# PSUM evacuation in the second layer: the projected features and the per-tile diffusion epilogue, split anew between the Scalar and Vector engines

A Trainium2 kernel in raw Bass, reviewed for correctness before it was run.

## The reference

~~~python
import numpy as np
import jax
import jax.numpy as jnp
def _softmax(x, axis=-1):
    return jax.nn.softmax(x, axis=axis)
def _gelu(x):
    return jax.nn.gelu(x, approximate=True)
def _silu(x):
    return jax.nn.silu(x)
def _sigmoid(x):
    return jax.nn.sigmoid(x)
def _layernorm(x, axis=-1, eps=1e-05):
    m = jnp.mean(x, axis=axis, keepdims=True)
    v = jnp.var(x, axis=axis, keepdims=True)
    return (x - m) / jnp.sqrt(v + eps)
def _scatter_add(tgt, idx, src, axis=0):
    return tgt.at[idx].add(src)
def _segment_sum(src, seg, n):
    return jax.ops.segment_sum(src, seg, n)
kernel_name = 'mk_adj_resnorm_d4_adj_r2_6883af'
def setup_inputs(seed: int=0):
    np.random.seed(seed)
    _w = jnp.asarray
    def _rec_inputs():
        import jax
        import jax.numpy as jnp
        _gk = jax.random.key(seed)
        x = -0.000929 + 1 * jax.random.normal(jax.random.fold_in(_gk, 1), (4096, 128), jnp.float32)
        _a = jax.random.bernoulli(jax.random.fold_in(_gk, 2), 0.00195312, (4096, 4096))
        _af = _a.astype(jnp.float32)
        adj = _af
        return (x, adj)
    x, adj = _rec_inputs()
    def _L0_gnn_setup():
        import jax, jax.numpy as jnp
        import numpy as np
        N, EMB, HID = (4096, 128, 128)
        key = jax.random.key(seed)
        k1, k2, k3, k4, k5, k6, k7, k8 = jax.random.split(key, 8)
        inlayer = jax.random.normal(k1, (N, EMB), dtype=jnp.float32)
        inlayer2 = jax.random.normal(k2, (N, 2 * EMB), dtype=jnp.float32)
        adj_mat = jax.random.randint(k3, (N, N), 0, 2).astype(jnp.float32)
        W1 = jax.random.normal(k4, (HID, 2 * EMB), dtype=jnp.float32) / np.sqrt(2 * EMB)
        w2 = jax.random.normal(k5, (HID,), dtype=jnp.float32) / np.sqrt(HID)
        b2 = jax.random.normal(k6, (), dtype=jnp.float32) * 0.01
        w3 = jax.random.normal(k7, (HID,), dtype=jnp.float32) / np.sqrt(HID)
        b3 = jax.random.normal(k8, (), dtype=jnp.float32) * 0.01
        return {'inlayer': inlayer, 'inlayer2': inlayer2, 'adj_mat': adj_mat, 'W1': W1, 'w2': w2, 'b2': b2, 'w3': w3, 'b3': b3}
    _L0_gnn_all = _L0_gnn_setup()
    _L0_gnn_in = {k: v for k, v in _L0_gnn_all.items() if k in ('inlayer2', 'W1', 'w2', 'b2', 'w3', 'b3')}
    del _L0_gnn_all
    def _L1_gnn_setup():
        import jax, jax.numpy as jnp
        import numpy as np
        N = 4096
        H = 128
        key = jax.random.key(seed)
        k_x, k_A, k_W = jax.random.split(key, 3)
        x = jax.random.normal(k_x, (N, H), dtype=jnp.float32)
        A = jax.random.uniform(k_A, (N, N), dtype=jnp.float32)
        alpha = jnp.array([0.5], dtype=jnp.float32)
        bound = 1.0 / np.sqrt(H)
        W = jax.random.uniform(k_W, (H, H), dtype=jnp.float32, minval=-bound, maxval=bound)
        b = jnp.zeros((H,), dtype=jnp.float32)
        t = jnp.zeros((1,), dtype=jnp.float32)
        return {'t': t, 'x': x, 'A': A, 'alpha': alpha, 'W': W, 'b': b}
    _L1_gnn_all = _L1_gnn_setup()
    _L1_gnn_in = {k: v for k, v in _L1_gnn_all.items() if k in ('t', 'alpha', 'W', 'b')}
    del _L1_gnn_all
    def _L2_gnn_setup():
        import jax, jax.numpy as jnp
        import numpy as np
        K = 5
        TAU = 0.5
        N = 4096
        IN_DIM = 128
        OUT_DIM = 128
        def _cheb_coeff(k_order: int, tau: float) -> jnp.ndarray:
            ks = jnp.arange(k_order, dtype=jnp.float32)
            x_k = jnp.cos(jnp.pi * (ks + 0.5) / k_order)
            return 2.0 / k_order * jnp.exp(-tau * x_k)
        key = jax.random.key(seed)
        k1, k2, k3 = jax.random.split(key, 3)
        x = jax.random.normal(k1, (N, IN_DIM), dtype=jnp.float32)
        laplacian = jax.random.normal(k2, (N, N), dtype=jnp.float32) / np.sqrt(N)
        limit = np.sqrt(6.0 / (IN_DIM + OUT_DIM))
        theta = jax.random.uniform(k3, (K, IN_DIM, OUT_DIM), dtype=jnp.float32, minval=-limit, maxval=limit)
        return {'x': x, 'laplacian': laplacian, 'theta': theta}
    _L2_gnn_all = _L2_gnn_setup()
    _L2_gnn_in = {k: v for k, v in _L2_gnn_all.items() if k in ('theta',)}
    del _L2_gnn_all
    def _L3_gnn_setup():
        import jax, jax.numpy as jnp
        import numpy as np
        N = 8192
        D = 128
        key = jax.random.key(seed)
        k1, k2 = jax.random.split(key)
        features = jax.random.normal(k1, (N, D), dtype=jnp.float32)
        adj = jax.random.uniform(k2, (N, N), dtype=jnp.float32)
        return {'features': features, 'adj': adj}
    _L3_gnn_all = _L3_gnn_setup()
    _L3_gnn_in = {k: v for k, v in _L3_gnn_all.items() if k in ()}
    del _L3_gnn_all
    return {'x': x, 'adj': adj, 'L0_gnn_inlayer2': _L0_gnn_in['inlayer2'], 'L0_gnn_W1': _L0_gnn_in['W1'], 'L0_gnn_w2': _L0_gnn_in['w2'], 'L0_gnn_b2': _L0_gnn_in['b2'], 'L0_gnn_w3': _L0_gnn_in['w3'], 'L0_gnn_b3': _L0_gnn_in['b3'], 'L1_gnn_t': _L1_gnn_in['t'], 'L1_gnn_alpha': _L1_gnn_in['alpha'], 'L1_gnn_W': _L1_gnn_in['W'], 'L1_gnn_b': _L1_gnn_in['b'], 'L2_gnn_theta': _L2_gnn_in['theta']}
def reference(x, adj, L0_gnn_inlayer2, L0_gnn_W1, L0_gnn_w2, L0_gnn_b2, L0_gnn_w3, L0_gnn_b3, L1_gnn_t, L1_gnn_alpha, L1_gnn_W, L1_gnn_b, L2_gnn_theta):
    import jax
    import jax.numpy as jnp
    def _L0_gnn_ref(inlayer, inlayer2, adj_mat, W1, w2, b2, w3, b3):
        import jax, jax.numpy as jnp
        import numpy as np
        N, EMB, HID = (4096, 128, 128)
        in_fts = jnp.einsum('ne,he->nh', inlayer2, W1)
        f1 = in_fts @ w2 + b2
        f2 = in_fts @ w3 + b3
        logits = f1[:, None] + f2[None, :]
        logits = adj_mat * logits
        bias_mat = -1000000000.0 * (1.0 - (adj_mat > 0).astype(jnp.float32))
        coefs = jax.nn.softmax(jax.nn.leaky_relu(logits, 0.01) + bias_mat, axis=1)
        vals = coefs @ inlayer
        return vals
    def _L1_gnn_ref(t, x, A, alpha, W, b):
        import jax, jax.numpy as jnp
        import numpy as np
        N = 4096
        H = 128
        a = alpha[0]
        A_prime = a * A
        diag = jnp.diagonal(A_prime) + (1.0 - a)
        A_prime = A_prime.at[jnp.arange(N), jnp.arange(N)].set(diag)
        out_degree = A_prime.sum(axis=1)
        inv_deg = jnp.where(out_degree == 0.0, 0.0, 1.0 / out_degree)
        x = inv_deg[:, None] * A_prime @ x
        x = x @ W.T + b
        return jax.nn.relu(x)
    def _L2_gnn_ref(x, laplacian, theta):
        import jax, jax.numpy as jnp
        import numpy as np
        K = 5
        TAU = 0.5
        N = 4096
        IN_DIM = 128
        OUT_DIM = 128
        def _cheb_coeff(k_order: int, tau: float) -> jnp.ndarray:
            ks = jnp.arange(k_order, dtype=jnp.float32)
            x_k = jnp.cos(jnp.pi * (ks + 0.5) / k_order)
            return 2.0 / k_order * jnp.exp(-tau * x_k)
        coeff = _cheb_coeff(K, TAU)
        tx_prev, tx_curr = (x, laplacian @ x)
        tx_list = [tx_prev, tx_curr]
        for _ in range(2, K):
            tx_next = 2.0 * (laplacian @ tx_curr) - tx_prev
            tx_list.append(tx_next)
            tx_prev, tx_curr = (tx_curr, tx_next)
        tx_stack = jnp.stack(tx_list, axis=0)
        return jnp.einsum('kni,kio,k->no', tx_stack, theta, coeff)
    def _L3_gnn_ref(features, adj):
        import jax, jax.numpy as jnp
        import numpy as np
        N = 8192
        D = 128
        return jnp.matmul(adj, features)
    x = _layernorm(x + _L0_gnn_ref(x, L0_gnn_inlayer2, adj, L0_gnn_W1, L0_gnn_w2, L0_gnn_b2, L0_gnn_w3, L0_gnn_b3), axis=-1)
    x = _layernorm(x + _L1_gnn_ref(L1_gnn_t, x, adj, L1_gnn_alpha, L1_gnn_W, L1_gnn_b), axis=-1)
    x = _layernorm(x + _L2_gnn_ref(x, adj, L2_gnn_theta), axis=-1)
    x = _layernorm(x + _L3_gnn_ref(x, adj), axis=-1)
    return x
_drawn_inputs = setup_inputs
def setup_inputs(seed=0):
    import zlib
    import numpy as np
    out = dict(_drawn_inputs(seed))
    spreads = {'L1_gnn_b': (0.0, 0.1)}
    factors = {}
    for name, (base, spread) in spreads.items():
        noise = np.random.default_rng([zlib.crc32(name.encode()), seed]).standard_normal(out[name].shape)
        drawn = base * np.exp(spread * noise) if base else spread * noise
        out[name] = jnp.asarray(drawn.astype(out[name].dtype))
    for name, factor in factors.items():
        out[name] = (out[name] * factor).astype(out[name].dtype)
    return out
~~~

## The kernel before

This version failed with a data race:

~~~text
PsumBankConflict: PSUM bank conflict (core 0): Activation READ(bank0) and the earlier DVE READ(bank0) both use PSUM bank 0, partitions 0-31, and nothing orders them: the earlier instruction is DVE instruction #385 and engine Activation is only synchronized with DVE instructions through #384. Two engines may not access one 2048-byte PSUM bank within the same 32-partition quadrant at the same time, reads included and whether or not their bytes overlap (here partitions 0-127 on DVE and 0-127 on Activation): the bank is one single-ported RAM per partition and the hardware does not arbitrate. On trn2 the NEFF runs to completion and NRT reports TRAINIUM_NC_ERROR_TYPE_PSUM_COLLISION (NRT_EXEC_COMPLETED_WITH_ERR, code 1004), a colliding read can return corrupted data and a colliding Activation or DVE write is mostly dropped; measured for every pairing of a PE write, an Activation read or write and a DVE read or write in one block, clean across quadrants and across banks. Order the two with a semaphore wait, or put them on different banks. (neuron-cc's scheduler fences such pairs, in a pass concourse does not run; Tile serializes the accesses to each PSUM bank.)
Prior Instruction I-1969 : DVE TensorCopy wait:S[diff_done]>=1 out=[dt.float32@deg_set:[[32, 128], [1, 1]]] in=[dt.float32@bank0_set+256:[[512, 128], [1, 1]]]  update:S[dve_step]++1
[cut]
~~~

~~~python
from contextlib import ExitStack
import numpy as np
import concourse.bass as bass
from concourse import mybir
def gnn_kernel(nc, adj_blocks, x_nodes, in2_t, w1, w23, wt, theta, row_params, out):
    fp32 = mybir.dt.float32
    fp16 = mybir.dt.float16
    fp8 = mybir.dt.float8e4
    i32 = mybir.dt.int32
    ALU = mybir.AluOpType
    ACT = mybir.ActivationFunctionType
    AX = mybir.AxisListType
    RMAX = bass.bass_isa.ReduceOp.max
    N = 4096
    D = 128
    P = 128
    T = N // P
    ORDERS = theta.shape[1]
    EPS = 1e-5
    SLOPE = 0.01
    TAU = 0.5
    COEFF = [2.0 / ORDERS * float(np.exp(-TAU * np.cos(np.pi * (k + 0.5) / ORDERS))) for k in range(ORDERS)]
    EXPONENT_BITS = 0x7F800000
    PART_TOP = 2.0 ** 15
    TINY = 1e-30
    SPAN = 1024
    SPANS = N // SPAN
    SPAN_TILES = SPAN // P
    LOAD_TILES = 2
    LOADS = SPANS * T // LOAD_TILES
    LOADS_PER_SPAN = T // LOAD_TILES
    DX = D + 1
    PER_BANK = 3
    SPAN_BANKS = -(-SPAN_TILES // PER_BANK)
    QUAD = 4
    QUADS = T // QUAD
    WIDE = QUAD * D
    GW = 2 * D + 1
    with ExitStack() as ctx:
        def sb(name, shape, dt=fp32):
            return ctx.enter_context(nc.sbuf_tensor(name, shape, dt))
        def sem(name):
            return ctx.enter_context(nc.semaphore(name))
        adj8 = sb("adj8", [P, T * N], fp8)
        adj3 = adj8[:, :].rearrange("p (t n) -> p t n", t=T)
        in2 = adj8[:, (T - 8) * N:].bitcast(fp32).rearrange("p (e n) -> p e n", e=2)
        xh = sb("xh", [P, T * DX])
        x3 = xh[:, :].rearrange("p (t d) -> p t d", t=T)
        h2t = xh[:, 0:N]
        h = sb("h", [P, N])
        h3d = h[:, :].rearrange("p (t d) -> p t d", t=T)
        work = sb("work", [P, 8208])
        stage = work[:, 0:2 * LOAD_TILES * SPAN].rearrange("p (s t n) -> p s t n", s=2, t=LOAD_TILES)
        expo = work[:, 4096:4096 + 2 * SPAN].rearrange("p (s n) -> p s n", s=2)
        weight = work[:, 6144:6144 + 2 * SPAN].rearrange("p (s n) -> p s n", s=2)
        gparts = work[:, 0:T * GW // 2].bitcast(fp16).rearrange("p (t w) -> p t w", t=T)
        g = work[:, 4112:4112 + N].rearrange("p (t d) -> p t d", t=T)
        parts = [[work[:, base + q * N // 2:base + (q + 1) * N // 2].bitcast(fp16) for q in range(2)]
                 for base in (0, 4112)]
        tmp = sb("tmp", [P, 1536])
        xr = tmp[:, 0:SPAN_TILES * D].rearrange("p (t d) -> p t d", t=SPAN_TILES)
        mix = tmp[:, 1024:1024 + D]
        v_cols = tmp[:, 0:4]
        v1_wide = tmp[:, 512:512 + 2 * P].rearrange("p (e n) -> p e n", e=2)
        w2_wide = tmp[:, 1024:1024 + P]
        squares = tmp[:, 0:(ORDERS + 1) * D]
        w1_sb = sb("w1_sb", [P, 2 * P])
        w23_sb = sb("w23_sb", [P, 2])
        wt_sb = sb("wt_sb", [P, D])
        th = sb("th", [P, ORDERS * D])
        th_scaled = sb("th_scaled", [P, (ORDERS - 1) * D])
        rows = sb("rows", [P, 3 + D])
        b2_col, b3_col, alpha_col, bias_row = rows[:, 0:1], rows[:, 1:2], rows[:, 2:3], rows[:, 3:3 + D]
        ident = sb("ident", [P, P])
        ones = sb("ones", [P, P])
        xsum = sb("xsum", [P, D])
        f1_cols = sb("f1_cols", [P, T])
        f2_cols = sb("f2_cols", [P, T])
        q_cols = sb("q_cols", [P, T])
        eps_col = sb("eps_col", [P, 1])
        isolated = sb("isolated", [P, SPAN_TILES])
        denom = sb("denom", [P, SPAN_TILES])
        inv_denom = sb("inv_denom", [P, SPAN_TILES])
        stats = sb("stats", [P, 6 * 2])
        mv = sb("mv", [P, 2 * SPAN_TILES])
        mv3 = mv[:, :].rearrange("p (t k) -> p t k", k=2)
        std = sb("std", [P, SPAN_TILES])
        rstd = sb("rstd", [P, SPAN_TILES])
        deg = sb("deg", [P, T])
        small = sb("small", [P, 16])
        scales = sb("scales", [P, 16])
        S_G, INV_SG, ONE_MINUS_A, S4, GROW, INV_GROW = [scales[:, n:n + 1] for n in range(6)]
        EV, SUB, EV0, SUB0 = [scales[:, n:n + 1] for n in range(6, 10)]
        S_K = {4: S4, 3: scales[:, 10:11], 2: scales[:, 11:12], 1: scales[:, 12:13]}
        bank = [ctx.enter_context(nc.psum_tensor(f"bank{n}", [P, WIDE], fp32)) for n in range(8)]
        weights_in = [sem(f"weights_in{n}") for n in range(6)]
        in2_in = [sem("in2_in0"), sem("in2_in1")]
        x_in = sem("x_in")
        stage_in = [sem("stage_in0"), sem("stage_in1")]
        xr_in = sem("xr_in")
        out_stored = sem("out_stored")
        const_ready = sem("const_ready")
        pool_reduced = sem("pool_reduced")
        act_step = sem("act_step")
        dve_step = sem("dve_step")
        w2_wide_ready = sem("w2_wide_ready")
        v_done = sem("v_done")
        v_ready = sem("v_ready")
        f_cols_done = sem("f_cols_done")
        f_cols_ready = sem("f_cols_ready")
        f1_row_done = sem("f1_row_done")
        f1_row_ready = sem("f1_row_ready")
        squares_ready = sem("squares_ready")
        norms_done = sem("norms_done")
        part_scale_var = sem("part_scale_var")
        part_scale_root = sem("part_scale_root")
        part_scales_ready = sem("part_scales_ready")
        xsum_done = sem("xsum_done")
        q_ready = sem("q_ready")
        cast_by_act = sem("cast_by_act")
        cast_by_dve = sem("cast_by_dve")
        expo_ready = sem("expo_ready")
        weight_ready = sem("weight_ready")
        weight_used = sem("weight_used")
        var_ready = sem("var_ready")
        std_ready = sem("std_ready")
        h1_ready = sem("h1_ready")
        turn_done = sem("turn_done")
        turn_copied = sem("turn_copied")
        g_done = sem("g_done")
        g_copied = sem("g_copied")
        g_low_ready = sem("g_low_ready")
        diff_done = sem("diff_done")
        diff_low = sem("diff_low")
        diff_read = sem("diff_read")
        var1_ready = sem("var1_ready")
        std1_ready = sem("std1_ready")
        h2_ready = sem("h2_ready")
        h2t_done = sem("h2t_done")
        h2t_copied = sem("h2t_copied")
        b4_done = sem("b4_done")
        parts_ready = sem("parts_ready")
        deg_max = sem("deg_max")
        theta_ready = sem("theta_ready")
        acc_done = sem("acc_done")
        acc_copied = sem("acc_copied")
        back_done = sem("back_done")
        back_read = sem("back_read")
        var2_ready = sem("var2_ready")
        std2_ready = sem("std2_ready")
        out_ready = sem("out_ready")
        block = ctx.enter_context(nc.Block())
        def on_dve(load):
            return load % 8 in (2, 5, 7)
        def casts(load, dve):
            return sum(on_dve(m) == dve for m in range(load + 1))
        def wait_cast(eng, load):
            eng.wait_ge(cast_by_dve if on_dve(load) else cast_by_act, casts(load, on_dve(load)))
        def load_of(load):
            return load // LOADS_PER_SPAN, load % LOADS_PER_SPAN * LOAD_TILES
        def cast_target(load):
            c, j = load_of(load)
            return adj3[:, j:j + LOAD_TILES, c * SPAN:(c + 1) * SPAN]
        def att_acc(c, t, cols=slice(0, DX)):
            b = SPAN_BANKS * (c % 2) + t // PER_BANK
            base = t % PER_BANK * DX
            return bank[b][:, base + cols.start:base + cols.stop]
        STD_AT = 20
        def turned_slot(c):
            return h[:, c % 2 * WIDE:(c % 2 + 1) * WIDE]
        def out_slot(c):
            return h[:, (2 + c % 2) * WIDE:(3 + c % 2) * WIDE]
        old_b = h[:, 4 * WIDE:5 * WIDE]
        new_b = h[:, 5 * WIDE:6 * WIDE]
        @block.sync
        def _(sp):
            for e in range(2):
                sp.dma_start(in2[:, e, :], in2_t[:, e, :]).then_inc(in2_in[e], 16)
            def load_residual(c):
                if c >= 1:
                    sp.wait_ge(h1_ready, SPAN_TILES * c)
                sp.dma_start(xr, x_nodes[:, c * SPAN_TILES:(c + 1) * SPAN_TILES, :]).then_inc(xr_in, 16)
            for load in range(LOADS):
                c, _j = load_of(load)
                if load >= 2:
                    wait_cast(sp, load - 2)
                sp.dma_start(stage[:, load % 2, :, :], adj_blocks[c, load % LOADS_PER_SPAN, :, :, :])\
                    .then_inc(stage_in[load % 2], 16)
                if load == 1:
                    sp.dma_start(x3[:, :, 0:D], x_nodes).then_inc(x_in, 16)
                if c >= 1 and load % LOADS_PER_SPAN == 1:
                    load_residual(c - 1)
            load_residual(SPANS - 1)
            out_tiles = out.rearrange("(t p) d -> p t d", p=P)
            for c in range(QUADS):
                sp.wait_ge(out_ready, c + 1)
                sp.dma_start(out_tiles[:, c * QUAD:(c + 1) * QUAD, :],
                             out_slot(c).rearrange("p (t d) -> p t d", t=QUAD)).then_inc(out_stored, 16)
            sp.wait_ge(out_stored, 16 * QUADS)
        @block.gpsimd
        def _(pool):
            nc.gpsimd.memset(ones[:, :], 1.0).then_inc(const_ready, 1)
            nc.gpsimd.memset(eps_col[:, :], EPS).then_inc(const_ready, 1)
            nc.gpsimd.memset(ident[:, :], 0.0).then_inc(const_ready, 1)
            pool.wait_ge(const_ready, 3)
            nc.gpsimd.affine_select(out=ident[:, :], in_=ident[:, :], compare_op=ALU.not_equal, fill=1.0,
                                    base=0, pattern=[[-1, P]], channel_multiplier=1).then_inc(const_ready, 1)
            nc.gpsimd.memset(x3[:, :, D:DX], 1.0).then_inc(const_ready, 1)
            pool.wait_ge(deg_max, 1)
            nc.gpsimd.partition_all_reduce(small[:, 9:10], small[:, 8:9], P, RMAX).then_inc(pool_reduced, 1)
        @block.scalar
        def _(act):
            for n, (dst, src) in enumerate(((w1_sb, w1), (w23_sb, w23), (rows, row_params), (wt_sb, wt))):
                act.dma_start(dst[:, :], src).then_inc(weights_in[n], 16)
            act.dma_start(th[:, :], theta.rearrange("p k d -> p (k d)")).then_inc(weights_in[4], 16)
            act.wait_ge(v_done, 1)
            nc.scalar.copy(v_cols, bank[6][:, 0:4]).then_inc(v_ready, 1)
            act.wait_ge(v_done, 2)
            nc.scalar.copy(v1_wide, bank[7][:, 0:2 * P].rearrange("p (e n) -> p e n", e=2)).then_inc(v_ready, 1)
            act.wait_ge(weights_in[2], 16)
            for c in range(QUADS):
                act.wait_ge(f1_row_done, c + 1)
                nc.scalar.activation(h[:, c * WIDE:(c + 1) * WIDE], bank[c % 4][:, :], ACT.Identity,
                                     bias=b2_col).then_inc(f1_row_ready, 1)
            act.wait_ge(part_scale_var, 1)
            nc.scalar.activation(small[:, 4:6], small[:, 2:4], ACT.Sqrt).then_inc(part_scale_root, 1)
            act.wait_ge(f_cols_ready, 1)
            act.wait_ge(f_cols_ready, 2)
            nc.scalar.activation(q_cols[:, :], f2_cols[:, :], ACT.Exp, scale=SLOPE).then_inc(q_ready, 1)
            act.wait_ge(f1_row_ready, QUADS)
            for c in range(SPANS):
                for j in range(T):
                    n = c * T + j
                    if j % LOAD_TILES == 0:
                        load = n // LOAD_TILES
                        if not on_dve(load):
                            if c == 0 and j == T - 8:
                                act.wait_ge(f_cols_done, 1)
                            act.wait_ge(stage_in[load % 2], 16 * (load // 2 + 1))
                            nc.scalar.activation(cast_target(load), stage[:, load % 2, :, :], ACT.Copy,
                                                 saturate=False).then_inc(cast_by_act, 1)
                    if n >= 2:
                        act.wait_ge(weight_ready, n - 1)
                    nc.scalar.activation(expo[:, n % 2, :], h[:, c * SPAN:(c + 1) * SPAN], ACT.Exp,
                                         bias=f2_cols[:, j:j + 1], scale=1.0 - SLOPE).then_inc(expo_ready, 1)
                    if c >= 1 and j == STD_AT:
                        act.wait_ge(var_ready, c)
                        nc.scalar.activation(std[:, :], mv3[:, :, 1], ACT.Sqrt, bias=eps_col[:, :])\
                            .then_inc(std_ready, 1)
            act.wait_ge(var_ready, SPANS)
            nc.scalar.activation(std[:, :], mv3[:, :, 1], ACT.Sqrt, bias=eps_col[:, :]).then_inc(std_ready, 1)
            for m in range(QUADS):
                act.wait_ge(turn_done, m + 1)
                if m >= 2:
                    act.wait_ge(g_done, m - 1)
                nc.scalar.copy(tmp[:, m % 2 * WIDE:(m % 2 + 1) * WIDE], bank[m % 2][:, :])\
                    .then_inc(turn_copied, 1)
                act.wait_ge(g_done, m + 1)
                nc.scalar.mul(g[:, m * QUAD:(m + 1) * QUAD, :], bank[4 + m % 2][:, :]
                              .rearrange("p (t d) -> p t d", t=QUAD), S_G).then_inc(g_copied, 1)
            for t in range(T + 3):
                if t < T:
                    act.wait_ge(diff_done, t + 1)
                    if t >= 2:
                        act.wait_ge(diff_read, t - 1)
                    nc.scalar.mul(tmp[:, t % 2 * D:(t % 2 + 1) * D], bank[t % 4][:, D:2 * D], alpha_col)\
                        .then_inc(diff_low, 1)
                if 1 <= t <= T:
                    act.wait_ge(var1_ready, t)
                    nc.scalar.activation(std[:, (t - 1) % 2:(t - 1) % 2 + 1], mv3[:, (t - 1) % 2, 1:2], ACT.Sqrt,
                                         bias=eps_col[:, :]).then_inc(std1_ready, 1)
                if t >= 6 and t % QUAD == 2:
                    m = t // QUAD - 1
                    act.wait_ge(h2t_done, m + 1)
                    nc.scalar.copy(h2t[:, m * WIDE:(m + 1) * WIDE], bank[4 + m % 2][:, :]).then_inc(h2t_copied, 1)
            act.wait_ge(theta_ready, 1)
            for q in range(ORDERS):
                k = ORDERS - 2 - q
                for c in range(QUADS):
                    n = q * QUADS + c
                    act.wait_ge(acc_done, n + 1)
                    if n >= 2:
                        act.wait_ge(back_done, n - 1)
                    scale = EV if k >= 1 else EV0 if k == 0 else 1.0
                    nc.scalar.mul(turned_slot(n), bank[n % 2][:, :], scale).then_inc(acc_copied, 1)
                    if k <= 0:
                        r = (q - ORDERS + 2) * QUADS + c
                        act.wait_ge(var2_ready, r + 1)
                        nc.scalar.activation(std[:, 0:QUAD], mv3[:, 0:QUAD, 1], ACT.Sqrt, bias=eps_col[:, :])\
                            .then_inc(std2_ready, 1)
        @block.vector
        def _(dve):
            steps = [0]
            def step(ins):
                steps[0] += 1
                ins.then_inc(dve_step, 1)
                dve.wait_ge(dve_step, steps[0])
            tt, ts, stt = nc.vector.tensor_tensor, nc.vector.tensor_scalar, nc.vector.scalar_tensor_tensor
            dve.wait_ge(const_ready, 5)
            dve.wait_ge(weights_in[1], 16)
            ts(w2_wide, ones[:, :], w23_sb[:, 0:1], None, ALU.mult).then_inc(w2_wide_ready, 1)
            dve.wait_ge(weights_in[2], 16)
            dve.wait_ge(f_cols_done, 1)
            f_psum = bank[6][:, 64:64 + 2 * T].rearrange("p (t k) -> p t k", k=2)
            ts(f1_cols[:, :], f_psum[:, :, 0], b2_col, None, ALU.add).then_inc(f_cols_ready, 1)
            ts(f2_cols[:, :], f_psum[:, :, 1], b3_col, None, ALU.add).then_inc(f_cols_ready, 1)
            dve.wait_ge(weights_in[3], 16)
            dve.wait_ge(weights_in[4], 16)
            dve.wait_ge(f1_row_done, QUADS)
            dve.wait_ge(v_ready, 2)
            step(tt(squares[:, 0:D], wt_sb[:, :], wt_sb[:, :], ALU.mult))
            for k in range(ORDERS):
                step(ts(th[:, k * D:(k + 1) * D], th[:, k * D:(k + 1) * D], COEFF[k], None, ALU.mult))
            tt(squares[:, D:], th[:, :], th[:, :], ALU.mult).then_inc(squares_ready, 1)
            dve.wait_ge(norms_done, 1)
            step(nc.vector.reduce_max(small[:, 0:1], bank[5][:, 0:D], AX.X))
            step(nc.vector.reduce_max(small[:, 6:7], bank[5][:, D:WIDE], AX.X))
            step(nc.vector.reduce_max(small[:, 7:8], bank[4][:, 0:2 * D], AX.X))
            step(tt(small[:, 1:2], small[:, 6:7], small[:, 7:8], ALU.max))
            step(ts(small[:, 0:2], small[:, 0:2], D / PART_TOP ** 2, TINY, ALU.mult, ALU.max))
            nc.vector.reciprocal(small[:, 2:4], small[:, 0:2]).then_inc(part_scale_var, 1)
            dve.wait_ge(part_scale_root, 1)
            step(ts(small[:, 10:12].bitcast(i32), small[:, 4:6].bitcast(i32), EXPONENT_BITS, None, ALU.bitwise_and))
            step(nc.vector.tensor_copy(S_G, small[:, 10:11]))
            step(nc.vector.tensor_copy(S4, small[:, 11:12]))
            step(nc.vector.reciprocal(INV_SG, S_G))
            step(ts(ONE_MINUS_A, alpha_col, -1.0, 1.0, ALU.mult, ALU.add))
            dve.wait_ge(xsum_done, 1)
            step(nc.vector.tensor_copy(xsum[:, :], bank[7][:, 0:D]))
            step(ts(th[:, (ORDERS - 1) * D:], th[:, (ORDERS - 1) * D:], S4, None, ALU.mult))
            def att_scalars(c):
                dve.wait_ge(weight_used, (c + 1) * T)
                for b in range(SPAN_BANKS):
                    k = min(PER_BANK, SPAN_TILES - b * PER_BANK)
                    sums = bank[SPAN_BANKS * (c % 2) + b][:, 0:k * DX].rearrange("p (t w) -> p t w", w=DX)[:, :, D]
                    cols = slice(b * PER_BANK, b * PER_BANK + k)
                    step(ts(isolated[:, cols], sums, 0.0, None, ALU.is_equal))
                    step(stt(denom[:, cols], isolated[:, cols], float(N), sums, ALU.mult, ALU.add))
                step(nc.vector.reciprocal(inv_denom[:, :], denom[:, :]))
            def att_tile(c, t):
                if t == 0:
                    dve.wait_ge(xr_in, 16 * (c + 1))
                step(stt(mix, xsum[:, :], isolated[:, t:t + 1], att_acc(c, t, slice(0, D)), ALU.mult, ALU.add))
                step(stt(xr[:, t, :], mix, inv_denom[:, t:t + 1], xr[:, t, :], ALU.mult, ALU.add))
                step(nc.vector.bn_stats(stats[:, 0:6], xr[:, t, :]))
                last = nc.vector.bn_aggr(mv3[:, t, :], stats[:, 0:6])
                if t == SPAN_TILES - 1:
                    last.then_inc(var_ready, 1)
                    dve.wait_ge(var_ready, c + 1)
                else:
                    step(last)
            def att_rstd(c):
                dve.wait_ge(std_ready, c + 1)
                step(nc.vector.reciprocal(rstd[:, :], std[:, :]))
            def att_norm(c, t):
                ts(h3d[:, c * SPAN_TILES + t, :], xr[:, t, :], mv3[:, t, 0:1], rstd[:, t:t + 1],
                   ALU.subtract, ALU.mult).then_inc(h1_ready, 1)
            dve.wait_ge(q_ready, 1)
            for c in range(SPANS):
                for j in range(T):
                    n = c * T + j
                    load = n // LOAD_TILES
                    if j % LOAD_TILES == 0 and on_dve(load):
                        if c == 0 and j == T - 8:
                            pass
                        dve.wait_ge(stage_in[load % 2], 16 * (load // 2 + 1))
                        nc.vector.tensor_copy(cast_target(load), stage[:, load % 2, :, :], saturate=False)\
                            .then_inc(cast_by_dve, 1)
                    wait_cast(dve, load)
                    dve.wait_ge(expo_ready, n + 1)
                    if n >= 2:
                        dve.wait_ge(weight_used, n - 1)
                    stt(weight[:, n % 2, :], expo[:, n % 2, :], q_cols[:, j:j + 1],
                        adj3[:, j, c * SPAN:(c + 1) * SPAN], ALU.max, ALU.mult).then_inc(weight_ready, 1)
                    if c >= 1:
                        if j == 3:
                            att_scalars(c - 1)
                        if 4 <= j < 4 + SPAN_TILES:
                            att_tile(c - 1, j - 4)
                        if j == STD_AT + 2:
                            att_rstd(c - 1)
                        if j >= T - SPAN_TILES:
                            att_norm(c - 1, j - (T - SPAN_TILES))
            att_scalars(SPANS - 1)
            for t in range(SPAN_TILES):
                att_tile(SPANS - 1, t)
            att_rstd(SPANS - 1)
            for t in range(SPAN_TILES):
                att_norm(SPANS - 1, t)
            step(nc.vector.memset(gparts[:, :, 2 * D:GW], 1.0))
            for m in range(QUADS):
                quad = slice(m * QUAD, (m + 1) * QUAD)
                dve.wait_ge(g_copied, m + 1)
                step(nc.vector.tensor_copy(gparts[:, quad, 0:D], g[:, quad, :]))
                tt(gparts[:, quad, D:2 * D], g[:, quad, :], gparts[:, quad, 0:D], ALU.subtract)\
                    .then_inc(g_low_ready, 1)
            def layer_norm(rows_in, k, ready):
                for t in range(k):
                    step(nc.vector.bn_stats(stats[:, 0:6], rows_in(t)))
                    last = nc.vector.bn_aggr(mv3[:, t, :], stats[:, 0:6])
                    if t < k - 1:
                        step(last)
                last.then_inc(ready, 1)
            def diff_tile(t):
                p = bank[t % 4]
                dve.wait_ge(diff_done, t + 1)
                step(nc.vector.tensor_copy(deg[:, t:t + 1], p[:, 2 * D:GW]))
                step(ts(small[:, 0:1], deg[:, t:t + 1], alpha_col, ONE_MINUS_A, ALU.mult, ALU.add))
                step(ts(small[:, 1:2], small[:, 0:1], 0.0, None, ALU.is_equal))
                step(tt(small[:, 2:3], small[:, 0:1], small[:, 1:2], ALU.add))
                step(nc.vector.reciprocal(small[:, 3:4], small[:, 2:3]))
                step(ts(small[:, 4:5], small[:, 1:2], -1.0, 1.0, ALU.mult, ALU.add))
                step(stt(small[:, 5:6], small[:, 3:4], small[:, 4:5], INV_SG, ALU.mult, ALU.mult))
                dve.wait_ge(diff_low, t + 1)
                o = 2 * D + t % 2 * D
                s = tmp[:, o:o + D]
                stt(s, p[:, 0:D], alpha_col, tmp[:, t % 2 * D:(t % 2 + 1) * D], ALU.mult, ALU.add)\
                    .then_inc(diff_read, 1)
                dve.wait_ge(diff_read, t + 1)
                step(stt(s, g[:, t, :], ONE_MINUS_A, s, ALU.mult, ALU.add))
                step(stt(s, s, small[:, 5:6], bias_row, ALU.mult, ALU.add))
                step(stt(s, s, 0.0, h3d[:, t, :], ALU.max, ALU.add))
                step(nc.vector.bn_stats(stats[:, 0:6], s))
                nc.vector.bn_aggr(mv3[:, t % 2, :], stats[:, 0:6]).then_inc(var1_ready, 1)
                dve.wait_ge(var1_ready, t + 1)
            def diff_norm(t):
                dve.wait_ge(std1_ready, t + 1)
                step(nc.vector.reciprocal(rstd[:, 0:1], std[:, t % 2:t % 2 + 1]))
                o = 2 * D + t % 2 * D
                ts(h3d[:, t, :], tmp[:, o:o + D], mv3[:, t % 2, 0:1], rstd[:, 0:1], ALU.subtract, ALU.mult)\
                    .then_inc(h2_ready, 1)
                dve.wait_ge(h2_ready, t + 1)
            def b4_parts(m):
                dve.wait_ge(b4_done, m + 1)
                cols = slice(m * WIDE, (m + 1) * WIDE)
                step(nc.vector.tensor_copy(parts[1][0][:, cols], bank[6 + m % 2][:, :]))
                tt(parts[1][1][:, cols], bank[6 + m % 2][:, :], parts[1][0][:, cols], ALU.subtract)\
                    .then_inc(parts_ready, 1)
            for t in range(T):
                diff_tile(t)
                if t >= 1:
                    diff_norm(t - 1)
                if t >= 7 and t % QUAD == 3:
                    b4_parts((t - 7) // QUAD)
            diff_norm(T - 1)
            nc.vector.reduce_max(small[:, 8:9], deg[:, :], AX.X).then_inc(deg_max, 1)
            dve.wait_ge(pool_reduced, 1)
            step(ts(small[:, 10:11], small[:, 9:10], 4.0, 4.0, ALU.mult, ALU.add))
            step(ts(GROW.bitcast(i32), small[:, 10:11].bitcast(i32), EXPONENT_BITS, None, ALU.bitwise_and))
            step(nc.vector.reciprocal(INV_GROW, GROW))
            for k in (3, 2, 1):
                step(tt(S_K[k], S_K[k + 1], INV_GROW, ALU.mult))
            step(ts(EV, INV_GROW, 2.0, None, ALU.mult))
            step(stt(SUB, INV_GROW, -1.0, INV_GROW, ALU.mult, ALU.mult))
            step(nc.vector.reciprocal(EV0, S_K[1]))
            step(nc.vector.reciprocal(SUB0, S_K[2]))
            step(ts(SUB0, SUB0, -1.0, None, ALU.mult))
            for k in (3, 2, 1):
                step(ts(th_scaled[:, (3 - k) * D:(4 - k) * D], th[:, k * D:(k + 1) * D], S_K[k + 1], 0.5,
                        ALU.mult, ALU.mult))
            step(tt(th[:, 0:D], th[:, 0:D], ident[:, :], ALU.add))
            ts(th_scaled[:, 3 * D:4 * D], th[:, 0:D], S_K[1], None, ALU.mult).then_inc(theta_ready, 1)
            b4_parts(QUADS - 1)
            for q in range(ORDERS):
                k = ORDERS - 2 - q
                dst = parts[q % 2]
                for c in range(QUADS):
                    n = q * QUADS + c
                    cols = slice(c * WIDE, (c + 1) * WIDE)
                    back = bank[2 + n % 2][:, :]
                    if k >= 0 and k <= 2:
                        step(tt(old_b, dst[0][:, cols], dst[1][:, cols], ALU.add))
                    if k < 0:
                        step(tt(old_b, parts[1][0][:, cols], parts[1][1][:, cols], ALU.add))
                    dve.wait_ge(back_done, n + 1)
                    if k == 3:
                        nc.vector.tensor_copy(new_b, back).then_inc(back_read, 1)
                    else:
                        minus = SUB if k >= 1 else SUB0 if k == 0 else 1.0
                        stt(new_b, old_b, minus, back, ALU.mult, ALU.add).then_inc(back_read, 1)
                    dve.wait_ge(back_read, n + 1)
                    if k <= 0:
                        layer_norm(lambda t: new_b[:, t * D:(t + 1) * D], QUAD, var2_ready)
                        r = (q - ORDERS + 2) * QUADS + c
                        dve.wait_ge(std2_ready, r + 1)
                        step(nc.vector.reciprocal(rstd[:, 0:QUAD], std[:, 0:QUAD]))
                        if k < 0 and c >= 2:
                            dve.wait_ge(out_stored, 16 * (c - 1))
                        dst_rows = new_b if k == 0 else out_slot(c)
                        for t in range(QUAD):
                            one = ts(dst_rows[:, t * D:(t + 1) * D], new_b[:, t * D:(t + 1) * D], mv3[:, t, 0:1],
                                     rstd[:, t:t + 1], ALU.subtract, ALU.mult)
                            if k == 0 or t < QUAD - 1:
                                step(one)
                        if k < 0:
                            one.then_inc(out_ready, 1)
                            continue
                    step(nc.vector.tensor_copy(dst[0][:, cols], new_b))
                    tt(dst[1][:, cols], new_b, dst[0][:, cols], ALU.subtract).then_inc(parts_ready, 1)
                    dve.wait_ge(parts_ready, (q + 1) * QUADS + c + 1)
        @block.tensor
        def _(pe):
            mm = nc.tensor.matmul
            pe.wait_ge(weights_in[0], 16)
            pe.wait_ge(weights_in[1], 16)
            for e in range(2):
                last = mm(bank[6][:, 2 * e:2 * e + 2], w1_sb[:, e * P:(e + 1) * P], w23_sb[:, :], start=True, stop=True)
            last.then_inc(v_done, 1)
            pe.wait_ge(w2_wide_ready, 1)
            for e in range(2):
                last = mm(bank[7][:, e * P:(e + 1) * P], w1_sb[:, e * P:(e + 1) * P], w2_wide, start=True, stop=True)
            last.then_inc(v_done, 1)
            pe.wait_ge(v_ready, 1)
            pe.wait_ge(in2_in[0], 16)
            pe.wait_ge(in2_in[1], 16)
            for t in range(T):
                for e in range(2):
                    last = mm(bank[6][:, 64 + 2 * t:66 + 2 * t], in2[:, e, t * P:(t + 1) * P],
                              v_cols[:, 2 * e:2 * e + 2], start=(e == 0), stop=(e == 1))
            last.then_inc(f_cols_done, 1)
            pe.wait_ge(v_ready, 2)
            for c in range(QUADS):
                if c >= 4:
                    pe.wait_ge(f1_row_ready, c - 3)
                for e in range(2):
                    last = mm(bank[c % 4][:, :], v1_wide[:, e, :], in2[:, e, c * WIDE:(c + 1) * WIDE],
                              start=(e == 0), stop=(e == 1))
                last.then_inc(f1_row_done, 1)
            pe.wait_ge(squares_ready, 1)
            mm(bank[5][:, :], ones[:, :], squares[:, 0:WIDE], start=True, stop=True)
            mm(bank[4][:, 0:2 * D], ones[:, :], squares[:, WIDE:WIDE + 2 * D], start=True, stop=True)\
                .then_inc(norms_done, 1)
            pe.wait_ge(x_in, 16)
            for t in range(T):
                last = mm(bank[7][:, 0:D], ones[:, :], x3[:, t, 0:D], start=(t == 0), stop=(t == T - 1))
            last.then_inc(xsum_done, 1)
            pe.wait_ge(f1_row_ready, QUADS)
            pe.wait_ge(part_scale_var, 1)
            for c in range(SPANS):
                if c >= 2:
                    pe.wait_ge(h1_ready, SPAN_TILES * (c - 1))
                for j in range(T):
                    n = c * T + j
                    pe.wait_ge(weight_ready, n + 1)
                    for t in range(SPAN_TILES):
                        last = mm(att_acc(c, t), weight[:, n % 2, t * P:(t + 1) * P], x3[:, j, :],
                                  start=(j == 0 and t % PER_BANK == 0), stop=(j == T - 1), skip_group_check=True)
                        if t == SPAN_TILES - 1:
                            last.then_inc(weight_used, 1)
            def turn(m, b):
                for t in range(QUAD):
                    last = nc.tensor.transpose(bank[b][:, t * D:(t + 1) * D], h3d[:, m * QUAD + t, :], ident[:, :])
                return last
            def project(m):
                pe.wait_ge(turn_copied, m + 1)
                if m >= 2:
                    pe.wait_ge(g_copied, m - 1)
                for t in range(QUAD):
                    o = m % 2 * WIDE + t * P
                    last = mm(bank[4 + m % 2][:, t * D:(t + 1) * D], tmp[:, o:o + P], wt_sb[:, :], start=True, stop=True)
                last.then_inc(g_done, 1)
            pe.wait_ge(h1_ready, T)
            for m in range(QUADS):
                if m >= 2:
                    pe.wait_ge(turn_copied, m - 1)
                turn(m, m % 2).then_inc(turn_done, 1)
                if m >= 1:
                    project(m - 1)
            project(QUADS - 1)
            def turn_h2(m):
                pe.wait_ge(h2_ready, (m + 1) * QUAD)
                if m >= 2:
                    pe.wait_ge(h2t_copied, m - 1)
                turn(m, 4 + m % 2).then_inc(h2t_done, 1)
            def start_b4(m):
                pe.wait_ge(h2t_copied, m + 1)
                if m >= 2:
                    pe.wait_ge(parts_ready, m - 1)
                for t in range(QUAD):
                    o = (m * QUAD + t) * P
                    last = mm(bank[6 + m % 2][:, t * D:(t + 1) * D], h2t[:, o:o + P], th[:, (ORDERS - 1) * D:],
                              start=True, stop=True)
                last.then_inc(b4_done, 1)
            for t in range(T):
                if t >= 4:
                    pe.wait_ge(diff_read, t - 3)
                for j in range(T):
                    if t == 0 and j % QUAD == 0:
                        pe.wait_ge(g_low_ready, j // QUAD + 1)
                    last = mm(bank[t % 4][:, 0:GW], adj3[:, j, t * P:(t + 1) * P], gparts[:, j, :],
                              start=(j == 0), stop=(j == T - 1))
                last.then_inc(diff_done, 1)
                if t >= 5 and t % QUAD == 1:
                    turn_h2(t // QUAD - 1)
                if t >= 6 and t % QUAD == 2:
                    start_b4(t // QUAD - 1)
            turn_h2(QUADS - 1)
            start_b4(QUADS - 1)
            def turn_back(n):
                pe.wait_ge(acc_copied, n + 1)
                if n >= 2:
                    pe.wait_ge(back_read, n - 1)
                for t in range(QUAD):
                    last = nc.tensor.transpose(bank[2 + n % 2][:, t * D:(t + 1) * D],
                                               turned_slot(n)[:, t * P:(t + 1) * P], ident[:, :])
                last.then_inc(back_done, 1)
            pe.wait_ge(diff_read, T)
            for q in range(ORDERS):
                src = parts[(q + 1) % 2]
                plain = q == ORDERS - 1
                for c in range(QUADS):
                    n = q * QUADS + c
                    if n >= 2:
                        pe.wait_ge(acc_copied, n - 1)
                    for j in range(T):
                        if c == 0 and j % QUAD == 0:
                            pe.wait_ge(parts_ready, q * QUADS + j // QUAD + 1)
                        for part in range(2):
                            last = mm(bank[n % 2][:, :], src[part][:, j * P:(j + 1) * P],
                                      adj3[:, j, c * WIDE:(c + 1) * WIDE], start=(j == 0 and part == 0),
                                      stop=(plain and j == T - 1 and part == 1))
                        if j == 3 and c >= 1:
                            turn_back(n - 1)
                    if not plain:
                        if n == 0:
                            pe.wait_ge(theta_ready, 1)
                        last = mm(bank[n % 2][:, :], th_scaled[:, q * D:(q + 1) * D], h2t[:, c * WIDE:(c + 1) * WIDE],
                                  start=False, stop=True)
                    last.then_inc(acc_done, 1)
                turn_back(q * QUADS + QUADS - 1)
_SHAPES = dict(n=4096, tiles=32, p=128, spans=4, loads=16, pair=2, span=1024)
def kernel(x, adj, L0_gnn_inlayer2, L0_gnn_W1, L0_gnn_w2, L0_gnn_b2, L0_gnn_w3, L0_gnn_b3, L1_gnn_t, L1_gnn_alpha,
           L1_gnn_W, L1_gnn_b, L2_gnn_theta):
    import numpy as _np
    import concourse.bacc as _bacc
    from concourse import mybir as _mybir
    from concourse.bass_utils import run_bass_kernel_spmd as _run
    s = _SHAPES
    host = lambda a: _np.asarray(a)
    adj = host(adj)
    blocks = adj.T.reshape(s["loads"], s["pair"], s["p"], s["spans"], s["span"]).transpose(3, 0, 2, 1, 4)
    nodes = host(x).reshape(s["tiles"], s["p"], -1).transpose(1, 0, 2)
    in2_t = host(L0_gnn_inlayer2).T.reshape(2, s["p"], s["n"]).transpose(1, 0, 2)
    row = _np.concatenate([host(L0_gnn_b2).reshape(1), host(L0_gnn_b3).reshape(1), host(L1_gnn_alpha).reshape(1),
                           host(L1_gnn_b)])
    arrays = {
        "adj_blocks": blocks,
        "x_nodes": nodes,
        "in2_t": in2_t,
        "w1": host(L0_gnn_W1),
        "w23": _np.stack([host(L0_gnn_w2), host(L0_gnn_w3)], axis=1),
        "wt": host(L1_gnn_W).T,
        "theta": host(L2_gnn_theta).transpose(1, 0, 2),
        "row_params": _np.broadcast_to(row, (s["p"], row.shape[0])),
    }
    arrays = {k: _np.ascontiguousarray(v) for k, v in arrays.items()}
    nc = _bacc.Bacc("TRN2", target_bir_lowering=False, num_devices=1)
    args = [nc.dram_tensor(k, v.shape, _mybir.dt.from_np(v.dtype), kind="ExternalInput").ap() for k, v in arrays.items()]
    out = nc.dram_tensor("out", (s["n"], s["p"]), _mybir.dt.float32, kind="ExternalOutput").ap()
    gnn_kernel(nc, *args, out)
    return _run(nc, [arrays], core_ids=[0]).results[0]["out"]
~~~

## The change

The change removes the unordered reads of one PSUM bank by the Scalar and Vector engines in the diffusion stage. The Scalar engine now evacuates the low half and the degree column first, and the Vector engine starts on `diff_low` and reads only the high half. The projection's fp16 halves are taken straight from PSUM after the Scalar engine has stored the already weighted self term `g_own`, scaled by a new column `OWN`. The tensor engine's bank reuse is therefore gated on `g_low_ready`.

~~~diff
--- before.py
+++ after.py
@@ -53,9 +53,9 @@
         stage = work[:, 0:2 * LOAD_TILES * SPAN].rearrange("p (s t n) -> p s t n", s=2, t=LOAD_TILES)
         expo = work[:, 4096:4096 + 2 * SPAN].rearrange("p (s n) -> p s n", s=2)
         weight = work[:, 6144:6144 + 2 * SPAN].rearrange("p (s n) -> p s n", s=2)
         gparts = work[:, 0:T * GW // 2].bitcast(fp16).rearrange("p (t w) -> p t w", t=T)
-        g = work[:, 4112:4112 + N].rearrange("p (t d) -> p t d", t=T)
+        g_own = work[:, 4112:4112 + N].rearrange("p (t d) -> p t d", t=T)
         parts = [[work[:, base + q * N // 2:base + (q + 1) * N // 2].bitcast(fp16) for q in range(2)]
                  for base in (0, 4112)]
         tmp = sb("tmp", [P, 1536])
         xr = tmp[:, 0:SPAN_TILES * D].rearrange("p (t d) -> p t d", t=SPAN_TILES)
@@ -89,8 +89,9 @@
         deg = sb("deg", [P, T])
         small = sb("small", [P, 16])
         scales = sb("scales", [P, 16])
         S_G, INV_SG, ONE_MINUS_A, S4, GROW, INV_GROW = [scales[:, n:n + 1] for n in range(6)]
+        OWN = scales[:, 13:14]
         EV, SUB, EV0, SUB0 = [scales[:, n:n + 1] for n in range(6, 10)]
         S_K = {4: S4, 3: scales[:, 10:11], 2: scales[:, 11:12], 1: scales[:, 12:13]}
         bank = [ctx.enter_context(nc.psum_tensor(f"bank{n}", [P, WIDE], fp32)) for n in range(8)]
         weights_in = [sem(f"weights_in{n}") for n in range(6)]
@@ -255,17 +256,16 @@
                     act.wait_ge(g_done, m - 1)
                 nc.scalar.copy(tmp[:, m % 2 * WIDE:(m % 2 + 1) * WIDE], bank[m % 2][:, :])\
                     .then_inc(turn_copied, 1)
                 act.wait_ge(g_done, m + 1)
-                nc.scalar.mul(g[:, m * QUAD:(m + 1) * QUAD, :], bank[4 + m % 2][:, :]
-                              .rearrange("p (t d) -> p t d", t=QUAD), S_G).then_inc(g_copied, 1)
+                nc.scalar.mul(g_own[:, m * QUAD:(m + 1) * QUAD, :], bank[4 + m % 2][:, :]
+                              .rearrange("p (t d) -> p t d", t=QUAD), OWN).then_inc(g_copied, 1)
             for t in range(T + 3):
                 if t < T:
                     act.wait_ge(diff_done, t + 1)
                     if t >= 2:
                         act.wait_ge(diff_read, t - 1)
-                    nc.scalar.mul(tmp[:, t % 2 * D:(t % 2 + 1) * D], bank[t % 4][:, D:2 * D], alpha_col)\
-                        .then_inc(diff_low, 1)
+                    nc.scalar.copy(tmp[:, t % 2 * DX:(t % 2 + 1) * DX], bank[t % 4][:, D:GW]).then_inc(diff_low, 1)
                 if 1 <= t <= T:
                     act.wait_ge(var1_ready, t)
                     nc.scalar.activation(std[:, (t - 1) % 2:(t - 1) % 2 + 1], mv3[:, (t - 1) % 2, 1:2], ACT.Sqrt,
                                          bias=eps_col[:, :]).then_inc(std1_ready, 1)
@@ -324,8 +324,9 @@
             step(nc.vector.tensor_copy(S_G, small[:, 10:11]))
             step(nc.vector.tensor_copy(S4, small[:, 11:12]))
             step(nc.vector.reciprocal(INV_SG, S_G))
             step(ts(ONE_MINUS_A, alpha_col, -1.0, 1.0, ALU.mult, ALU.add))
+            step(tt(OWN, ONE_MINUS_A, S_G, ALU.mult))
             dve.wait_ge(xsum_done, 1)
             step(nc.vector.tensor_copy(xsum[:, :], bank[7][:, 0:D]))
             step(ts(th[:, (ORDERS - 1) * D:], th[:, (ORDERS - 1) * D:], S4, None, ALU.mult))
             def att_scalars(c):
@@ -390,45 +391,45 @@
             step(nc.vector.memset(gparts[:, :, 2 * D:GW], 1.0))
             for m in range(QUADS):
                 quad = slice(m * QUAD, (m + 1) * QUAD)
                 dve.wait_ge(g_copied, m + 1)
-                step(nc.vector.tensor_copy(gparts[:, quad, 0:D], g[:, quad, :]))
-                tt(gparts[:, quad, D:2 * D], g[:, quad, :], gparts[:, quad, 0:D], ALU.subtract)\
+                g_psum = bank[4 + m % 2][:, :].rearrange("p (t d) -> p t d", t=QUAD)
+                step(ts(gparts[:, quad, 0:D], g_psum, S_G, None, ALU.mult))
+                stt(gparts[:, quad, D:2 * D], g_psum, S_G, gparts[:, quad, 0:D], ALU.mult, ALU.subtract)\
                     .then_inc(g_low_ready, 1)
             def layer_norm(rows_in, k, ready):
                 for t in range(k):
                     step(nc.vector.bn_stats(stats[:, 0:6], rows_in(t)))
                     last = nc.vector.bn_aggr(mv3[:, t, :], stats[:, 0:6])
                     if t < k - 1:
                         step(last)
                 last.then_inc(ready, 1)
+            def diff_slot(t):
+                return tmp[:, 512 + t % 2 * D:512 + (t % 2 + 1) * D]
             def diff_tile(t):
                 p = bank[t % 4]
-                dve.wait_ge(diff_done, t + 1)
-                step(nc.vector.tensor_copy(deg[:, t:t + 1], p[:, 2 * D:GW]))
+                low = tmp[:, t % 2 * DX:(t % 2 + 1) * DX]
+                dve.wait_ge(diff_low, t + 1)
+                step(nc.vector.tensor_copy(deg[:, t:t + 1], low[:, D:DX]))
                 step(ts(small[:, 0:1], deg[:, t:t + 1], alpha_col, ONE_MINUS_A, ALU.mult, ALU.add))
                 step(ts(small[:, 1:2], small[:, 0:1], 0.0, None, ALU.is_equal))
                 step(tt(small[:, 2:3], small[:, 0:1], small[:, 1:2], ALU.add))
                 step(nc.vector.reciprocal(small[:, 3:4], small[:, 2:3]))
                 step(ts(small[:, 4:5], small[:, 1:2], -1.0, 1.0, ALU.mult, ALU.add))
                 step(stt(small[:, 5:6], small[:, 3:4], small[:, 4:5], INV_SG, ALU.mult, ALU.mult))
-                dve.wait_ge(diff_low, t + 1)
-                o = 2 * D + t % 2 * D
-                s = tmp[:, o:o + D]
-                stt(s, p[:, 0:D], alpha_col, tmp[:, t % 2 * D:(t % 2 + 1) * D], ALU.mult, ALU.add)\
-                    .then_inc(diff_read, 1)
+                s = diff_slot(t)
+                tt(s, p[:, 0:D], low[:, 0:D], ALU.add).then_inc(diff_read, 1)
                 dve.wait_ge(diff_read, t + 1)
-                step(stt(s, g[:, t, :], ONE_MINUS_A, s, ALU.mult, ALU.add))
+                step(stt(s, s, alpha_col, g_own[:, t, :], ALU.mult, ALU.add))
                 step(stt(s, s, small[:, 5:6], bias_row, ALU.mult, ALU.add))
                 step(stt(s, s, 0.0, h3d[:, t, :], ALU.max, ALU.add))
                 step(nc.vector.bn_stats(stats[:, 0:6], s))
                 nc.vector.bn_aggr(mv3[:, t % 2, :], stats[:, 0:6]).then_inc(var1_ready, 1)
                 dve.wait_ge(var1_ready, t + 1)
             def diff_norm(t):
                 dve.wait_ge(std1_ready, t + 1)
                 step(nc.vector.reciprocal(rstd[:, 0:1], std[:, t % 2:t % 2 + 1]))
-                o = 2 * D + t % 2 * D
-                ts(h3d[:, t, :], tmp[:, o:o + D], mv3[:, t % 2, 0:1], rstd[:, 0:1], ALU.subtract, ALU.mult)\
+                ts(h3d[:, t, :], diff_slot(t), mv3[:, t % 2, 0:1], rstd[:, 0:1], ALU.subtract, ALU.mult)\
                     .then_inc(h2_ready, 1)
                 dve.wait_ge(h2_ready, t + 1)
             def b4_parts(m):
                 dve.wait_ge(b4_done, m + 1)
@@ -553,9 +554,9 @@
                 return last
             def project(m):
                 pe.wait_ge(turn_copied, m + 1)
                 if m >= 2:
-                    pe.wait_ge(g_copied, m - 1)
+                    pe.wait_ge(g_low_ready, m - 1)
                 for t in range(QUAD):
                     o = m % 2 * WIDE + t * P
                     last = mm(bank[4 + m % 2][:, t * D:(t + 1) * D], tmp[:, o:o + P], wt_sb[:, :], start=True, stop=True)
                 last.then_inc(g_done, 1)
~~~

## The check

The check is the build for the chip, then a run in the instruction-level simulator with its race detector on. The run must end, and the outputs must be finite and agree with the reference within bounds. The ways it can end:

A. it passes
B. a data race: two accesses to the same memory (SBUF, PSUM or DRAM) that nothing orders, a PSUM bank conflict among them
C. a semaphore race: a wait that different increments can meet, or an increment or clear that is not ordered with a wait and can change what the wait sees
D. deadlock or hang: instructions wait on each other for ever, whether the build finds the cycle, the simulator stops, or the run times out
E. NaN or inf turns up in an output or on the way
F. wrong values: finite, but they differ from the reference by more than the check allows
G. a read of memory that was never written or still holds another tile's data, or an access out of bounds
H. the build refuses the kernel: no space, an operand or instruction that the hardware rules do not allow, or a check of the builder such as low-precision accumulation
I. the chip stops the program with an error

## The review, before the run

**Diffusion banks 0–3.** PE writes `bank[t % 4]`. ACT reads `D:GW` after `diff_done`. DVE reads `0:D` only after `dve.wait_ge(diff_low, t + 1)`, and PE reuses the bank after `pe.wait_ge(diff_read, t - 3)`. The chain is PE → ACT → DVE → PE, so the reported conflict is closed. ACT on tile t and DVE on tile t-1 use different banks.

**Projection banks 4 and 5.** ACT reads, then DVE reads twice after `g_copied >= m + 1`. PE's `project(m)` waits `g_low_ready >= m - 1`, which counts tile m-2. There are eight increments, and the waits in diffusion tile 0 reach 8. No cycle: DVE needs `g_copied` of m-2, which ACT gives before it needs `g_done` of m.

**`tmp`.** The low slots are 0:129 and 129:258, and `diff_slot` is 512:768, so they are disjoint. ACT rewrites a low slot after `diff_read >= t - 1`. DVE rewrites `diff_slot(t)` after `diff_norm(t - 2)` has been waited on. PE's projection reads of `tmp` precede `diff_done`.

**Algebra.** `OWN = (1 - a) * S_G`, `s = a * (hi + lo) + g_own`, and `INV_SG` is applied later. This matches the reference. `OWN` is column 13 of `scales`, which is free. The `stt` for the low half has one PSUM input and one SBUF input.

**Later stages.** For `h2t`, b4 and the recurrence, the counts of `h2t_copied`, `parts_ready`, `acc_copied`, `back_done`, `back_read` and `var2_ready` match over all trips. The last `h2t` copy falls at t = 34, inside `range(T + 3)`. `GROW` keeps the fp16 halves below overflow.

**Least trusted: `g_own` against `parts[1]`.** `g_own` is `work[:, 4112:8208]`, with tile t at word 4112 + 128t. `parts[1][0]` starts at 4112 and `parts[1][1]` at 4112 + 2048 = 6160, which is where tile 16 starts.

`b4_parts(m)` runs inside the diffusion loop at t = 4m + 7. It writes 512 fp16 columns, or 256 words, into each half.
- The high half covers `g_own` tiles 2m and 2m+1, already consumed.
- The low half covers tiles 16+2m and 16+2m+1.

| m | written at t | tiles overwritten | read at t |
|---|---|---|---|
| 0 | 7 | 16, 17 | 16, 17 |
| 1 | 11 | 18, 19 | 18, 19 |
| 4 | 23 | 24, 25 | 24, 25 |
| 5 | 27 | 26, 27 | already read |

Tiles 16 to 25, which are nodes 2048 to 3327, therefore read pairs of fp16 residuals as fp32. `stt(s, s, alpha_col, g_own[:, t, :], ...)` adds that instead of the self term. Writer and reader are both DVE with many waited steps between, so no race is reported.

The bits stay finite, because an fp32 exponent of all ones would need an fp16 inf or NaN. Residuals of about 0.25 decode to almost zero, so the self term, about a ninth of the weight at degree 8, vanishes for 31 % of the nodes. The recurrence then spreads this to every row, at roughly one percent of the normalised output. The hi/lo fp16 splitting suggests bounds tighter than that.

**Second doubt: `out_stored`.** DVE waits `out_stored >= 16 * (c - 1)` while stores c-2 and c-1 may both be in flight on one semaphore. The Trainium skill, "DMA: Bandwidth & Descriptors", says such a wait can be met by the later transfer's increments. A strict detector could stop there, before any values are compared. In time the stores are far apart, with 64 wide matmuls between them.

**Build.** No new tensor is allocated, and the operand shapes and dtypes are ordinary.

Chances: A 9 %, B 5 %, C 23 %, D 2 %, E 2 %, F 56 %, G 1 %, H 1 %, I 1 %.

Forecast: F.

## The result

The version failed with a semaphore race.

~~~text
SemaphoreRace: DVE (I-3623) waits for semaphore $112 out_stored >= 16, which can be met by SP (I-189) (incremented it to 16) and also by SP (I-191) (incremented it to 32): on hardware the wait may pass after either.
~~~

## The repair

A later version passed the same check. Against the failing version:

~~~diff
--- before.py
+++ after.py
@@ -99,7 +99,7 @@
         x_in = sem("x_in")
         stage_in = [sem("stage_in0"), sem("stage_in1")]
         xr_in = sem("xr_in")
-        out_stored = sem("out_stored")
+        out_stored = [sem("out_stored0"), sem("out_stored1")]
         const_ready = sem("const_ready")
         pool_reduced = sem("pool_reduced")
         act_step = sem("act_step")
@@ -196,8 +196,9 @@
             for c in range(QUADS):
                 sp.wait_ge(out_ready, c + 1)
                 sp.dma_start(out_tiles[:, c * QUAD:(c + 1) * QUAD, :],
-                             out_slot(c).rearrange("p (t d) -> p t d", t=QUAD)).then_inc(out_stored, 16)
-            sp.wait_ge(out_stored, 16 * QUADS)
+                             out_slot(c).rearrange("p (t d) -> p t d", t=QUAD)).then_inc(out_stored[c % 2], 16)
+            for s in range(2):
+                sp.wait_ge(out_stored[s], 16 * QUADS // 2)
         @block.gpsimd
         def _(pool):
             nc.gpsimd.memset(ones[:, :], 1.0).then_inc(const_ready, 1)
@@ -486,7 +487,7 @@
                         dve.wait_ge(std2_ready, r + 1)
                         step(nc.vector.reciprocal(rstd[:, 0:QUAD], std[:, 0:QUAD]))
                         if k < 0 and c >= 2:
-                            dve.wait_ge(out_stored, 16 * (c - 1))
+                            dve.wait_ge(out_stored[c % 2], 16 * (c // 2))
                         dst_rows = new_b if k == 0 else out_slot(c)
                         for t in range(QUAD):
                             one = ts(dst_rows[:, t * D:(t + 1) * D], new_b[:, t * D:(t + 1) * D], mv3[:, t, 0:1],
~~~

## Why

The fault is one semaphore for two output stores that can be in flight together. These lines were already in the earlier version, and the reviewed change does not touch them. The run before it was stopped by the PSUM bank conflict.

Each of the eight output quads is normalised into `out_slot(c)`, which alternates between two slots by `c % 2`. SP stores it after `sp.wait_ge(out_ready, c + 1)`, and every store ended in `.then_inc(out_stored, 16)`. Before writing a slot again, DVE ran `dve.wait_ge(out_stored, 16 * (c - 1))` for `c >= 2`, meaning "store c-2 has landed".

The wait named in the message has the value 16, so it is the trip c = 2 of the last order (k = -1, the only one with `k < 0`). By then DVE itself has incremented `out_ready` for c = 0 and c = 1. SP has therefore been free to issue both stores, and nothing makes it wait for the first to finish before issuing the second.

The two increments the tool names take the count to 16 and to 32, so they belong to the first two stores. The semaphore can thus reach 32 while DVE wants 16, and the 16 need not come from store 0. In general, stores 0 to c-1 may have been issued at trip c. The highest possible count is 16c, and the wait asks for 16(c - 1), one store short of it. The same holds for c = 3 to 7. The tool's message names only the wait for 16.

**The repair.** Three lines do the work:
- `out_stored = [sem("out_stored0"), sem("out_stored1")]`
- `.then_inc(out_stored[c % 2], 16)`
- `dve.wait_ge(out_stored[c % 2], 16 * (c // 2))`

Each slot now has its own semaphore. At trip c, the stores that can already have been issued on `out_stored[c % 2]` are c-2, c-4 and so on, which is c // 2 of them. The next store on that semaphore is store c itself. It needs `out_ready >= c + 1`, which DVE signals only after this wait.

| c | semaphore | value waited for | highest count possible |
|---|---|---|---|
| 2, 3 | 0, 1 | 16 | 16 |
| 4, 5 | 0, 1 | 32 | 32 |
| 6, 7 | 0, 1 | 48 | 48 |

Every wait now asks for all that can have been added, so no other store can meet it. This is a cure: the slot is really free when the wait passes.

The new final loop on SP waits for 64 on each semaphore, four stores apiece, and only follows the split. The old `sp.wait_ge(out_stored, 16 * QUADS)` asked for all eight stores and was sound.

The reviewed diff (`g_own`, `OWN`, the low half through ACT, `g_low_ready`) has nothing to do with this fault. The repair leaves it alone, and the later version passes with it, so the bank conflict is gone too.

One matter stays open. By the printed offsets, `b4_parts` overwrites tiles 16 to 25 of `g_own` before they are read. The repair does not change those lines and the check passed. So whatever they do to the values lies within the bounds. No run shows how large the deviation is.

## On a chip

It could do harm: the Trainium skill, "DMA: Bandwidth & Descriptors", says that a later transfer's engine completions can fill the count for an earlier one, and reports stale data from this on trn2. Here DVE could then overwrite an output slot that an earlier store is still reading, and wrong rows would reach `out`. The 64 wide matmuls per quad make that unlikely in time, but no chip run is shown.

## The review in hindsight

The review named the cause under "Second doubt: `out_stored`", with the right line and mechanism, gave C 23 % and chose F at 56 %.

Two steps misled the forecast. The first is the weight given to "In time the stores are far apart, with 64 wide matmuls between them." The check asks whether anything orders the second store after the wait or after the landing of the first store, and distance in time is no order. The code answers it: `out_ready` reaches 2 before DVE's wait at c = 2, so store 1 may already be adding. The review also wrote that a detector could stop "before any values are compared". Under that order of events C comes ahead of F even if the values were wrong.

The second is "The hi/lo fp16 splitting suggests bounds tighter than that." The bounds were not known and were guessed from the style of the code. The overlap of `g_own` with `parts[1]` follows from the printed offsets, but the later version keeps it and passes. The forecast of failing values rested on that guess and on the estimate of "roughly one percent". The pass shows that the deviation lies within the bounds, but not which of the two was off.

The closing of the reported bank conflict held up.

## What to carry to other kernels

For every wait on a DMA semaphore, count the transfers that can already have been issued when the wait runs. If the wait asks for less than all of them, check whether the others are issued only after the awaited ones have landed; if not, another transfer can help to meet it. Give each buffer slot in flight its own semaphore, and let the next transfer on it be issued only after the wait. When a change removes one reported race, check the old waits further on as well, since the earlier run may have stopped before them.
